# Prologue of the pair-tile pipeline: tile 0 taken out of the generic tile routines and tile 1's input work moved ahead on the tensor, scalar and vector engines

A Trainium2 kernel in raw Bass, reviewed for correctness before it was run.

## The reference

~~~python
import numpy as np
import jax
import jax.numpy as jnp
def _softmax(x, axis=-1):
    return jax.nn.softmax(x, axis=axis)
def _gelu(x):
    return jax.nn.gelu(x, approximate=True)
def _silu(x):
    return jax.nn.silu(x)
def _sigmoid(x):
    return jax.nn.sigmoid(x)
def _layernorm(x, axis=-1, eps=1e-05):
    m = jnp.mean(x, axis=axis, keepdims=True)
    v = jnp.var(x, axis=axis, keepdims=True)
    return (x - m) / jnp.sqrt(v + eps)
def _scatter_add(tgt, idx, src, axis=0):
    return tgt.at[idx].add(src)
def _segment_sum(src, seg, n):
    return jax.ops.segment_sum(src, seg, n)
kernel_name = 'mk_flamingo_gated_d1_seqx_r8_f01f62'
def setup_inputs(seed: int=0):
    np.random.seed(seed)
    _w = jnp.asarray
    def _rec_inputs():
        import jax
        import jax.numpy as jnp
        _rk = jax.random.key(seed)
        x = -0.000125 + 0.9999 * jax.random.normal(jax.random.fold_in(_rk, 1), (4, 256, 256), jnp.float32)
        _lenS = 256 - jax.random.randint(jax.random.fold_in(_rk, 7), (4,), 0, max(1, 256 // 4) + 1, jnp.int32)
        _lenS2 = 256 - jax.random.randint(jax.random.fold_in(_rk, 8), (4,), 0, max(1, 256 // 4) + 1, jnp.int32)
        fside_BxS2xS2_0 = -3.05549e-07 + 0.0199987 * jax.random.normal(jax.random.fold_in(_rk, 11), (4, 256, 256), jnp.float32)
        _ctx_1024P = jax.random.normal(jax.random.fold_in(_rk, 12), (4, 16, 128), jnp.float32)
        _ctx_1024c = jax.random.dirichlet(jax.random.fold_in(_rk, 512), 0.3 * jnp.ones((16,), jnp.float32), (4, 256))
        _ctx_1024t = jnp.einsum('bsk,bkd->bsd', _ctx_1024c, _ctx_1024P)
        _ctx_1024t = _ctx_1024t * jax.lax.rsqrt(jnp.mean(jnp.square(_ctx_1024t)) + 1e-12) * 0.953939
        ctx_1024 = 6.82029e-06 + 0.0200006 * (_ctx_1024t + 0.3 * jax.random.normal(jax.random.fold_in(_rk, 612), (4, 256, 128), jnp.float32))
        _g = jax.random.normal(jax.random.fold_in(_rk, 9001), (2, 1), jnp.float32)
        _g = jnp.sign(_g) * jnp.maximum(jnp.abs(_g), 1.0) + (_g == 0) * 1.0
        g_xattn = _g[0]
        g_ffn = _g[1]
        return (x, fside_BxS2xS2_0, ctx_1024, g_xattn, g_ffn)
    x, fside_BxS2xS2_0, ctx_1024, g_xattn, g_ffn = _rec_inputs()
    def _L0_xattn_setup():
        import jax, jax.numpy as jnp
        import numpy as np
        EPS = 1e-06
        QMAX = 127.0
        def _smooth_quant_linear(x, w):
            amax_x = jnp.max(jnp.abs(x), axis=0)
            amax_w = jnp.max(jnp.abs(w), axis=0)
            s = jnp.sqrt(jnp.maximum(amax_x, EPS) / jnp.maximum(amax_w, EPS))
            s = jnp.maximum(s, EPS)
            xs = x / s
            ws = w * s
            x_scale = jnp.maximum(jnp.max(jnp.abs(xs), axis=-1, keepdims=True), EPS) / QMAX
            w_scale = jnp.maximum(jnp.max(jnp.abs(ws), axis=-1, keepdims=True), EPS) / QMAX
            x_q = jnp.clip(jnp.round(xs / x_scale), -QMAX, QMAX)
            w_q = jnp.clip(jnp.round(ws / w_scale), -QMAX, QMAX)
            return x_q @ w_q.T * x_scale * w_scale.T
        def _expert_forward(xe, guw, dw):
            h = _smooth_quant_linear(xe, guw)
            gate, up = jnp.split(h, 2, axis=-1)
            a = jax.nn.silu(gate) * up
            return _smooth_quant_linear(a, dw)
        key = jax.random.key(seed)
        k1, k2, k3 = jax.random.split(key, 3)
        E, T, D, I = (8, 256, 256, 128)
        x = jax.random.normal(k1, (E, T, D), dtype=jnp.float32)
        gate_up_weight = jax.random.normal(k2, (E, 2 * I, D), dtype=jnp.float32) * 0.02
        down_weight = jax.random.normal(k3, (E, D, I), dtype=jnp.float32) * 0.02
        return {'x': x, 'gate_up_weight': gate_up_weight, 'down_weight': down_weight}
    _L0_xattn_all = _L0_xattn_setup()
    _L0_xattn_in = {k: v for k, v in _L0_xattn_all.items() if k in ()}
    del _L0_xattn_all
    def _L0_ffn_setup():
        import jax, jax.numpy as jnp
        import numpy as np
        B, S, H, I, E, K, R = (4, 128, 256, 896, 8, 2, 64)
        SCALING = 16.0 / 64.0
        key = jax.random.key(seed)
        ks = jax.random.split(key, 14)
        rn = lambda k, shape, sc: jax.random.normal(k, shape, jnp.float32) * sc
        x = rn(ks[0], (B, S, H), 1.0)
        expert_wealth = jnp.full((E,), 100.0, jnp.float32)
        conf_W = rn(ks[1], (E, H), 0.02)
        conf_b = ((jnp.arange(E) - E / 2.0) * 0.1).astype(jnp.float32)
        base_gate = rn(ks[2], (H, I), H ** (-0.5))
        base_up = rn(ks[3], (H, I), H ** (-0.5))
        base_down = rn(ks[4], (I, H), I ** (-0.5))
        gate_A = rn(ks[5], (E, H, R), H ** (-0.5))
        gate_B = rn(ks[6], (E, R, I), 0.01)
        up_A = rn(ks[7], (E, H, R), H ** (-0.5))
        up_B = rn(ks[8], (E, R, I), 0.01)
        down_A = rn(ks[9], (E, I, R), I ** (-0.5))
        down_B = rn(ks[10], (E, R, H), 0.01)
        return {'hidden_states': x, 'expert_wealth': expert_wealth, 'conf_W': conf_W, 'conf_b': conf_b, 'base_gate': base_gate, 'base_up': base_up, 'base_down': base_down, 'gate_A': gate_A, 'gate_B': gate_B, 'up_A': up_A, 'up_B': up_B, 'down_A': down_A, 'down_B': down_B}
    _L0_ffn_all = _L0_ffn_setup()
    _L0_ffn_in = {k: v for k, v in _L0_ffn_all.items() if k in ('expert_wealth', 'conf_W', 'conf_b', 'base_gate', 'base_up', 'base_down', 'gate_A', 'gate_B', 'up_A', 'up_B', 'down_A', 'down_B')}
    del _L0_ffn_all
    return {'x': x, 'fside_BxS2xS2_0': fside_BxS2xS2_0, 'ctx_1024': ctx_1024, 'g_xattn': g_xattn, 'g_ffn': g_ffn, 'L0_ffn_expert_wealth': _L0_ffn_in['expert_wealth'], 'L0_ffn_conf_W': _L0_ffn_in['conf_W'], 'L0_ffn_conf_b': _L0_ffn_in['conf_b'], 'L0_ffn_base_gate': _L0_ffn_in['base_gate'], 'L0_ffn_base_up': _L0_ffn_in['base_up'], 'L0_ffn_base_down': _L0_ffn_in['base_down'], 'L0_ffn_gate_A': _L0_ffn_in['gate_A'], 'L0_ffn_gate_B': _L0_ffn_in['gate_B'], 'L0_ffn_up_A': _L0_ffn_in['up_A'], 'L0_ffn_up_B': _L0_ffn_in['up_B'], 'L0_ffn_down_A': _L0_ffn_in['down_A'], 'L0_ffn_down_B': _L0_ffn_in['down_B']}
def reference(x, fside_BxS2xS2_0, ctx_1024, g_xattn, g_ffn, L0_ffn_expert_wealth, L0_ffn_conf_W, L0_ffn_conf_b, L0_ffn_base_gate, L0_ffn_base_up, L0_ffn_base_down, L0_ffn_gate_A, L0_ffn_gate_B, L0_ffn_up_A, L0_ffn_up_B, L0_ffn_down_A, L0_ffn_down_B):
    import jax
    import jax.numpy as jnp
    def _L0_xattn_ref(x, gate_up_weight, down_weight):
        import jax, jax.numpy as jnp
        import numpy as np
        EPS = 1e-06
        QMAX = 127.0
        def _smooth_quant_linear(x, w):
            amax_x = jnp.max(jnp.abs(x), axis=0)
            amax_w = jnp.max(jnp.abs(w), axis=0)
            s = jnp.sqrt(jnp.maximum(amax_x, EPS) / jnp.maximum(amax_w, EPS))
            s = jnp.maximum(s, EPS)
            xs = x / s
            ws = w * s
            x_scale = jnp.maximum(jnp.max(jnp.abs(xs), axis=-1, keepdims=True), EPS) / QMAX
            w_scale = jnp.maximum(jnp.max(jnp.abs(ws), axis=-1, keepdims=True), EPS) / QMAX
            x_q = jnp.clip(jnp.round(xs / x_scale), -QMAX, QMAX)
            w_q = jnp.clip(jnp.round(ws / w_scale), -QMAX, QMAX)
            return x_q @ w_q.T * x_scale * w_scale.T
        def _expert_forward(xe, guw, dw):
            h = _smooth_quant_linear(xe, guw)
            gate, up = jnp.split(h, 2, axis=-1)
            a = jax.nn.silu(gate) * up
            return _smooth_quant_linear(a, dw)
        return jax.vmap(_expert_forward)(x, gate_up_weight, down_weight)
    def _L0_ffn_ref(hidden_states, expert_wealth, conf_W, conf_b, base_gate, base_up, base_down, gate_A, gate_B, up_A, up_B, down_A, down_B):
        import jax, jax.numpy as jnp
        import numpy as np
        B, S, H, I, E, K, R = (4, 128, 256, 896, 8, 2, 64)
        SCALING = 16.0 / 64.0
        x = hidden_states
        conf = jax.nn.sigmoid(jnp.einsum('bsh,eh->bse', x, conf_W) + conf_b)
        bids = conf * expert_wealth
        top_bids, sel = jax.lax.top_k(bids, K)
        routing = jax.nn.softmax(top_bids, axis=-1)
        base_g = jnp.einsum('bsh,hi->bsi', x, base_gate)
        base_u = jnp.einsum('bsh,hi->bsi', x, base_up)
        out = jnp.zeros_like(x)
        for e in range(E):
            g = base_g + x @ gate_A[e] @ gate_B[e] * SCALING
            u = base_u + x @ up_A[e] @ up_B[e] * SCALING
            h = jax.nn.silu(g) * u
            oe = h @ base_down + h @ down_A[e] @ down_B[e] * SCALING
            we = jnp.sum(routing * (sel == e), axis=-1)
            out = out + we[..., None] * oe
        return out
    x = x + jnp.tanh(g_xattn[0]) * _L0_xattn_ref(_layernorm(x, axis=-1), fside_BxS2xS2_0, ctx_1024)
    x = x + jnp.tanh(g_ffn[0]) * _L0_ffn_ref(_layernorm(x, axis=-1), L0_ffn_expert_wealth, L0_ffn_conf_W, L0_ffn_conf_b, L0_ffn_base_gate, L0_ffn_base_up, L0_ffn_base_down, L0_ffn_gate_A, L0_ffn_gate_B, L0_ffn_up_A, L0_ffn_up_B, L0_ffn_down_A, L0_ffn_down_B)
    return x
_drawn_inputs = setup_inputs
def setup_inputs(seed=0):
    import zlib
    import numpy as np
    out = dict(_drawn_inputs(seed))
    spreads = {'L0_ffn_expert_wealth': (100.0, 0.6)}
    factors = {'fside_BxS2xS2_0': 5.904,
     'ctx_1024': 5.792,
     'L0_ffn_conf_W': 7.166,
     'L0_ffn_conf_b': 4.886,
     'L0_ffn_gate_A': 5.682,
     'L0_ffn_gate_B': 5.668,
     'L0_ffn_up_A': 5.858,
     'L0_ffn_up_B': 5.821,
     'L0_ffn_down_A': 5.927,
     'L0_ffn_down_B': 5.881}
    for name, (base, spread) in spreads.items():
        noise = np.random.default_rng([zlib.crc32(name.encode()), seed]).standard_normal(out[name].shape)
        drawn = base * np.exp(spread * noise) if base else spread * noise
        out[name] = jnp.asarray(drawn.astype(out[name].dtype))
    for name, factor in factors.items():
        out[name] = (out[name] * factor).astype(out[name].dtype)
    return out
~~~

## The kernel before

This version passed the check below.

Parts that the change does not touch are left out, as marked.

~~~python
from contextlib import ExitStack
import concourse.bass as bass
from concourse import mybir
ALU = mybir.AluOpType
ACT = mybir.ActivationFunctionType
F32 = mybir.dt.float32
F32R = mybir.dt.float32r
I32 = mybir.dt.int32
U32 = mybir.dt.uint32
BF16 = mybir.dt.bfloat16
AX_X = mybir.AxisListType.X
P = 128
EPS = 1e-6
LN_EPS = 1e-5
QMAX = 127.0
ROUND = 1.5 * 2.0 ** 23
BIG = 3.0e38
GE = 2
def pair_tiles(pairs, groups):
    return (pairs + groups * (P - 1)) // P
def products_of(m):
    def split_product(outs, hi, lo, whi, wlo, first, last):
        n = len(outs)
        for i in range(n):
            m.matmul(outs[i], hi, whi[i], start=first, stop=False, skip_group_check=True)
        for i in range(n):
            m.matmul(outs[i], hi, wlo[i], start=False, stop=False, skip_group_check=True)
        for i in range(n):
            ins = m.matmul(outs[i], lo, whi[i], start=False, stop=last, skip_group_check=True)
        return ins
    return split_product
def build(nc, x, fside, ctxw, g_xattn, g_ffn, wealth, conf_W, conf_b,
          base_gate, base_up, base_down, gate_A, gate_B, up_A, up_B, down_A, down_B, xn, gun, yg, out):
    NB, S, H = x.shape
    I2 = ctxw.shape[2]
    E, _, R = gate_A.shape
    I = base_gate.shape[1]
    ER = E * R
    SCALING = 16.0 / 64.0
    TB = S // P
    NT = NB * TB
    HC, EC, IC = H // P, ER // P, I // P
    IH = I // 2
    K = 2
    NG = K * NT
    PAIRS = NG * P
    G = E // GE
    GR = GE * R
    PT = pair_tiles(PAIRS, G)
    assert yg.shape[0] == PAIRS + PT * P and GR == P and NG * P == 2 * NB * S
    assert PT % 2 == 1
    assert TB == 2 and HC == 2 and I2 == P and ER == 512 and IH <= 512 and fside.shape[1] == S
    stack = ExitStack()
    with stack:
        def sem(name):
            return stack.enter_context(nc.semaphore(name))
        def sb(name, shape, dt=F32, scope=stack):
            return scope.enter_context(nc.sbuf_tensor(name, shape, dt))
        def ps(name, shape, dt=F32, scope=stack):
            return scope.enter_context(nc.psum_tensor(name, shape, dt))
        xs_all = sb("x_resid", [P, NT, H])
        ident = sb("ident", [P, P])
        identb = sb("identb", [P, P], BF16)
        WB_hi = sb("WB_hi", [P, 2, G, I], F32R)
        WB_lo = sb("WB_lo", [P, 2, G, I], F32R)
        WA_hi = sb("WA_hi", [P, HC, 2, G, GR], F32R)
        WA_lo = sb("WA_lo", [P, HC, 2, G, GR], F32R)
        WdA_hi = sb("WdA_hi", [P, IC, G, GR], F32R)
        WdA_lo = sb("WdA_lo", [P, IC, G, GR], F32R)
        WdB_hi = sb("WdB_hi", [P, G, H], F32R)
        WdB_lo = sb("WdB_lo", [P, G, H], F32R)
        RING, RW = 4, 512
        raw = sb("raw", [P, RING, RW])
        gid = sb("gid", [1, PT], I32)
        dest = sb("dest", [P, PT], I32)
        tok = sb("tok", [P, PT], I32)
        mask = sb("mask", [P, PT, GE])
        share = sb("share", [P, K, NT])
        gates = sb("gates", [P, 2])
        base_scope = ExitStack()
        Wbase_hi = sb("Wbase_hi", [P, 2, HC, I], F32R, base_scope)
        Wbase_lo = sb("Wbase_lo", [P, 2, HC, I], F32R, base_scope)
        part1 = ExitStack()
        with part1:
            def s1(name, shape, dt=F32):
                return sb(name, shape, dt, part1)
            ones = s1("ones", [P, P])
            bst = s1("bst", [P, NT, 6])
            mv = s1("mv", [P, NT, 2])
            rstd = s1("rstd", [P, NT])
            amx = s1("amx", [P, 2, NB, HC])
            s_rs = s1("s_rs", [P, 2, NB, HC])
            tmp8 = s1("tmp8", [P, NB, HC])
            am1 = s1("am1", [P, NB, 4])
            inv1 = s1("inv1", [P, NB, 4])
            sc1 = s1("sc1", [P, NB, 4])
            amx2 = s1("amx2", [P, 2, NB])
            s_rs2 = s1("s_rs2", [P, 2, NB])
            tmp4 = s1("tmp4", [P, NB])
            am2 = s1("am2", [P, NB, 4])
            inv2 = s1("inv2", [P, NB, 4])
            sc2 = s1("sc2", [P, NB, 4])
            sc2g = s1("sc2g", [P, NB, TB])
            bst2 = s1("bst2", [P, NT, 6])
            mv2 = s1("mv2", [P, NT, 2])
            rstd2 = s1("rstd2", [P, NT])
            cW = s1("cW", [E, H])
            cWT_hi = s1("cWT_hi", [P, HC, E], F32R)
            cWT_lo = s1("cWT_lo", [P, HC, E], F32R)
            rows = s1("rows", [P, 2, E])
            gin = s1("gin", [P, 2])
            warm = s1("warm", [P, 1])
            rounder = s1("rounder", [P, 2])
            bids = s1("bids", [P, NT, E])
            eq = s1("eq", [P, NT, E])
# ... lines 116 to 167 left out
        with part2:
# ... lines 169 to 175 left out
            xaT_lo = s2("xaT_lo", [P, 2, P], F32R)
            Wd_hi = s2("Wd_hi", [P, IC, H + GR], F32R)
            Wd_lo = s2("Wd_lo", [P, IC, H + GR], F32R)
            gb = s2("gb", [P, I])
            hbuf = s2("hbuf", [P, I])
            hT_hi = s2("hT_hi", [P, IC, P], F32R)
            hT_lo = s2("hT_lo", [P, IC, P], F32R)
            zb = s2("zb", [P, GE, R])
            zT_hi = s2("zT_hi", [P, P], F32R)
# ... lines 185 to 194 left out
        with psum:
            A = [ps(f"bank{i}", [P, 512], F32, psum) for i in range(8)]
# ... lines 197 to 230 left out
        s_logit, s_sig, s_bids, s_route, s_dif, s_share = sem("s_logit"), sem("s_sig"), sem("s_bids"), sem("s_route"), sem("s_dif"), sem("s_share")
        s_zero, s_warm, s_rounder = sem("s_zero"), sem("s_warm"), sem("s_rounder")
        s_before, s_onesb, s_iota = sem("s_before"), sem("s_onesb"), sem("s_iota")
        s_before0 = sem("s_before0")
# ... lines 235 to 255 left out
        def add_rows(source, hi, lo):
            for i in range(2):
                cols = slice(i * IH, (i + 1) * IH)
                add([(view(len(chunks))[:, 0:IH], source[:, cols])], hi[:, cols], lo[:, cols], IH)
        for gu, w in enumerate((base_gate, base_up)):
            for c in range(HC):
                add_rows(w[c * P:(c + 1) * P, :], Wbase_hi[:, gu, c, :], Wbase_lo[:, gu, c, :])
        CH_BASE = len(chunks)
        for c in range(HC):
            for gu, w in enumerate((gate_A, up_A)):
                add([(view(len(chunks)).rearrange("p (e r) -> p e r", e=E), w[:, c * P:(c + 1) * P, :].rearrange("e h r -> h e r"))],
                    WA_hi[:, c, gu].rearrange("p g r -> p (g r)"), WA_lo[:, c, gu].rearrange("p g r -> p (g r)"), ER)
        CH_A = len(chunks)
        for gu, w in enumerate((gate_B, up_B)):
            for g in range(G):
                add_rows(w[GE * g:GE * (g + 1)].rearrange("e r i -> (e r) i"), WB_hi[:, gu, g, :], WB_lo[:, gu, g, :])
        CH_B = len(chunks)
        for c in range(IC):
            add([(view(len(chunks)).rearrange("p (e r) -> p e r", e=E), down_A[:, c * P:(c + 1) * P, :].rearrange("e i r -> i e r"))],
                WdA_hi[:, c].rearrange("p g r -> p (g r)"), WdA_lo[:, c].rearrange("p g r -> p (g r)"), ER)
        CH_DA = len(chunks)
# ... lines 277 to 286 left out
        NCH = len(chunks)
# ... lines 288 to 290 left out
        PRE = NT - 2
# ... lines 292 to 432 left out
        def _(act):
# ... lines 434 to 474 left out
            act.wait_ge(s_rounder, 2)
            a.activation(warm[:, :], ones[:, 0:1], ACT.Silu).then_inc(s_warm, 1)
            for step in range(NB + 2):
                if step < NB:
# ... lines 479 to 491 left out
            for b in range(NB):
                act.wait_ge(s_deq1, b + 1)
                a.activation(hq[:, b % 2, :, 0:I2], hq[:, b % 2, :, 0:I2], ACT.Silu).then_inc(s_sg, 1)
            act.wait_ge(d_small, 80)
            a.activation(gates[:, :], gin[:, :], ACT.Tanh).then_inc(s_gate, 1)
            split(3)
            act.wait_ge(s_ratio2, 1)
# ... lines 499 to 522 left out
            for b in range(NB):
# ... lines 524 to 527 left out
                split(2)
            def base_out(t):
                for gu, (made, copied, pp) in enumerate(((s_bg, s_bgc, pG), (s_bu, s_buc, pU))):
                    act.wait_ge(made, t + 1)
                    if t >= 2 and gu == 0:
                        act.wait_ge(d_bn[t % 2], 16 * (t // 2))
                    elif t == 0 and gu == 0:
                        act.wait_ge(s_x1, NB)
                    a.copy(brow[:, t % 2, gu].rearrange("p (a i) -> p a i", a=2), pp[:, :, 0:IH]).then_inc(copied, 1)
                act.wait_ge(s_bgc, t + 1)
                act.wait_ge(s_buc, t + 1)
                a.dma_start(gun[t * P:(t + 1) * P, :], brow[:, t % 2].rearrange("p a i -> p (a i)")).then_inc(d_bn[t % 2], 16)
            x2_hi(NB - 1)
            base_out(0)
            for b in range(NB):
                act.wait_ge(s_confT, b + 1)
# ... lines 544 to 546 left out
            split(2)
            base_out(1)
            split(2)
            base_out(2)
            act.wait_ge(s_dif, 1)
            a.activation(share[:, 0, :], dif[:, :], ACT.Sigmoid).then_inc(s_share, 1)
            a.activation(share[:, 1, :], dif[:, :], ACT.Sigmoid, scale=-1.0).then_inc(s_share, 1)
            for t in range(3, PRE):
                split(3)
                base_out(t)
            split(CH_1)
            act.wait_ge(s_plan, 1)
            act.wait_ge(d_xn, 16 * NB)
            act.wait_ge(s_share, 3)
            def x_hi(j):
                act.wait_ge(s_xT, j + 1)
                if not (isinstance(j, int) and j == 0):
                    act.wait_ge(s_A, j)
                if isinstance(j, int) and j == 1:
                    act.wait_ge(s_direct, 1)
                a.copy(xT_hi[:, :, :].rearrange("p c q -> p (c q)"), pX[:, 0:H]).then_inc(s_xhi, 1)
            def xa_hi(j, first=False):
                act.wait_ge(s_xaT, j + 1)
                if not first:
                    act.wait_ge(s_u, j)
                a.copy(xaT_hi[:, :, :].rearrange("p a q -> p (a q)"), pX[:, H:H + 2 * P]).then_inc(s_xahi, 1)
            def group(j):
                src = gid[0:1, j:j + 1] if isinstance(j, int) else gid[0:1, bass.ds(j, 1)]
                return act.value_load(src, min_val=0, max_val=G - 1)
            def down_A_group(j, i, g):
                if isinstance(j, int) and j == 0:
                    act.wait_ge(s_wlo, CH_DA)
                else:
                    act.wait_ge(s_down, j)
                to, w = ((Wd_hi, WdA_hi), (Wd_lo, WdA_lo))[i]
                a.copy(to[:, :, H:H + GR], w[:, :, bass.ds(g, 1), :].rearrange("p c a r -> p c (a r)")).then_inc(s_Wd, 1)
            def silu(j):
                act.wait_ge(s_gadd, j + 1)
                a.activation(gb[:, :], gb[:, :], ACT.Silu).then_inc(s_silu, 1)
            def h_hi(j, first=False):
                act.wait_ge(s_hT, j + 1)
                if not first:
                    act.wait_ge(s_down, j)
                a.copy(hT_hi[:, :, :].rearrange("p c q -> p (c q)"),
                       pT[:, :, :].rearrange("p a q -> p (a q)")[:, 0:I]).then_inc(s_hhi, 1)
            def z_hi(j, first=False):
                act.wait_ge(s_zT, j + 1)
                if not first:
                    act.wait_ge(s_y, j)
                a.copy(zT_hi[:, :], pX[:, 0:P]).then_inc(s_zhi, 1)
            def tile(j, back=True, back2=True, back3=True, last=False):
                if back:
                    g = group(j - 1)
                    h_hi(j - 1, not back2)
                if back2:
                    z_hi(j - 2, not back3)
                if back:
                    down_A_group(j - 1, 0, g)
                    down_A_group(j - 1, 1, g)
                if not last:
                    x_hi(j + 1)
                silu(j)
                if not last:
                    xa_hi(j + 1)
            x_hi(0)
            base_out(PRE)
            xa_hi(0, first=True)
            for t in range(PRE + 1, NT):
                base_out(t)
            for i in range(2):
                act.wait_ge(d_bn[i], 16 * NT // 2)
            split(NCH - CH_1, NCH)
            tile(0, back=False, back2=False)
            tile(1, back2=False)
            tile(2, back3=False)
            with act.Fori(3, PT - 1) as j:
                tile(j)
            tile(PT - 1, last=True)
            g = group(PT - 1)
            h_hi(PT - 1)
            z_hi(PT - 2)
            down_A_group(PT - 1, 0, g)
            down_A_group(PT - 1, 1, g)
            z_hi(PT - 1)
            for t in range(NT):
                act.wait_ge(d_rows[t // TB], 16 * K)
                a.activation(yr[:, 1, t, :], yr[:, 1, t, :], ACT.Copy, scale=share[:, 1, t:t + 1]).then_inc(s_second, 1)
        @block.vector
        def _(dve):
            v = nc.vector
            chains = [0]
            s_chain = sem("s_chain")
            def link(ins):
                ins.then_inc(s_chain, 1)
                chains[0] += 1
                dve.wait_ge(s_chain, chains[0])
            for t in range(NT):
                dve.wait_ge(d_x[t // TB], 16)
                v.bn_stats(bst[:, t, :], xs_all[:, t, :]).then_inc(s_stat, 1)
            for t in range(NT):
                dve.wait_ge(s_stat, t + 1)
                ins = v.bn_aggr(mv[:, t, :], bst[:, t, :])
            link(ins)
            v.tensor_scalar(mv[:, :, 1], mv[:, :, 1], LN_EPS, None, ALU.add).then_inc(s_var, 1)
            for b in range(NB):
                dve.wait_ge(s_wT, b + 1)
                v.tensor_reduce(amx[:, 1, b, :], A[4 + b][:, :].rearrange("p (c s) -> p c s", c=HC), AX_X, ALU.max,
                                apply_absolute_value=True).then_inc(s_wamax, 1)
            dve.wait_ge(s_std, 1)
            v.reciprocal(rstd[:, :], rstd[:, :]).then_inc(s_rstd, 1)
# ... lines 657 to 660 left out
            for b in range(NB):
                dve.wait_ge(s_xT1, b + 1)
                v.tensor_reduce(amx[:, 0, b, :], A[b][:, :].rearrange("p (c s) -> p c s", c=HC), AX_X, ALU.max,
                                apply_absolute_value=True).then_inc(s_xamax, 1)
            dve.wait_ge(s_xamax, NB)
            dve.wait_ge(s_wamax, NB)
# ... lines 667 to 671 left out
            for b in range(NB):
                dve.wait_ge(s_cT, b // 2 + 1)
                v.tensor_reduce(amx2[:, 1, b:b + 1], A[6 + b // 2][:, (b % 2) * S:(b % 2 + 1) * S], AX_X, ALU.max,
                                apply_absolute_value=True).then_inc(s_camax, 1)
            dve.wait_ge(s_sq, 1)
            v.tensor_scalar(s_rs[:, 1], s_rs[:, 1], EPS, None, ALU.max).then_inc(s_srs, 1)
# ... lines 678 to 680 left out
            def smooth(b):
# ... lines 682 to 687 left out
                dve.wait_ge(s_smooth, 2 * b + 2)
                v.tensor_reduce(am1[:, b, :], q1[:, :, b, :], AX_X, ALU.max, apply_absolute_value=True).then_inc(s_am1, 1)
                dve.wait_ge(s_am1, b + 1)
                scales(am1[:, b, :], inv1[:, b, :], sc1[:, b, :], s_inv1, b)
# ... lines 692 to 723 left out
            for b in range(NB):
                dve.wait_ge(s_aT, b + 1)
                ins = v.tensor_reduce(amx2[:, 0, b:b + 1], A[b][:, 0:S], AX_X, ALU.max, apply_absolute_value=True)
            link(ins)
            dve.wait_ge(s_camax, NB)
# ... lines 729 to 734 left out
            def smooth2(b):
                dve.wait_ge(s_bc2, b + 1)
                dve.wait_ge(d_c, 16 * NB)
                link(v.tensor_tensor(q2[:, b].rearrange("p (w j) q -> p w j q", w=2), q2[:, b].rearrange("p (w j) q -> p w j q", w=2),
                                     A[b][:, 0:2 * I2].rearrange("p (w q) -> p w q", w=2).unsqueeze(2).to_broadcast([P, 2, 2, I2]),
                                     ALU.mult))
                link(v.tensor_reduce(am2[:, b, :], q2[:, b], AX_X, ALU.max, apply_absolute_value=True))
                scales(am2[:, b, :], inv2[:, b, :], sc2[:, b, :], s_inv2, b)
                dve.wait_ge(s_inv2, b + 1)
                v.tensor_scalar(sc2g[:, b, :], sc2[:, b, 0:2], gates[:, 0:1], None, ALU.mult).then_inc(s_sc2g, 1)
            dve.wait_ge(s_a, NB)
            dve.wait_ge(s_gate, 1)
# ... lines 747 to 829 left out
            CNT = NG * G
# ... lines 831 to 870 left out
            dve.wait_ge(s_share, 2)
            v.tensor_scalar(share[:, :, :], share[:, :, :], gates[:, 1:2], None, ALU.mult).then_inc(s_share, 1)
            dve.wait_ge(s_plan, 1)
            dve.wait_ge(s_share, 3)
            dve.wait_ge(d_xn, 16 * NB)
            def x_lo(j):
                dve.wait_ge(s_xhi, j + 1)
                v.tensor_tensor(xT_lo[:, :, :].rearrange("p c q -> p (c q)"), pX[:, 0:H],
                                xT_hi[:, :, :].rearrange("p c q -> p (c q)"), ALU.subtract).then_inc(s_xlo, 1)
            def mask_of(j, a):
# ... lines 881 to 883 left out
                return m_.unsqueeze(1).unsqueeze(3).to_broadcast([P, a, GE, R])
            def xa_mask(j, first=False):
                dve.wait_ge(s_A, j + 1)
                if not first:
                    dve.wait_ge(s_xaT, j)
                v.tensor_tensor(xa[:, :, :, :], pX[:, H:2 * H].rearrange("p (a e r) -> p a e r", a=2, e=GE), mask_of(j, 2),
                                ALU.mult).then_inc(s_xac, 1)
            def z_mask(j, first=False):
                dve.wait_ge(s_down, j + 1)
                if not first:
                    dve.wait_ge(s_zT, j)
                v.tensor_tensor(zb[:, :, :], pY[:, H:H + GR].rearrange("p (e r) -> p e r", e=GE), mask_of(j, 1),
                                ALU.mult).then_inc(s_zc, 1)
            def xa_lo(j):
                dve.wait_ge(s_xahi, j + 1)
                v.tensor_tensor(xaT_lo[:, :, :].rearrange("p a q -> p (a q)"), pX[:, H:H + 2 * P],
                                xaT_hi[:, :, :].rearrange("p a q -> p (a q)"), ALU.subtract).then_inc(s_xalo, 1)
            def halves(ap):
                return ap.rearrange("p (a i) -> p a i", a=2)
            def g_add(j, slot, first=False):
                dve.wait_ge(s_g, j + 1)
                if first:
# ... lines 906 to 909 left out
                v.tensor_tensor(halves(gb[:, :]), pG[:, :, 0:IH], halves(bin_[:, slot, 0, :]), ALU.add).then_inc(s_gadd, 1)
            def u_add(j, slot, first=False):
                dve.wait_ge(s_u, j + 1)
                if first:
# ... lines 914 to 916 left out
                v.tensor_tensor(halves(hbuf[:, :]), pU[:, :, 0:IH], halves(bin_[:, slot, 1, :]), ALU.add).then_inc(s_uadd, 1)
            def h_mul(j):
                dve.wait_ge(s_silu, j + 1)
                dve.wait_ge(s_uadd, j + 1)
                v.tensor_tensor(hbuf[:, :], hbuf[:, :], gb[:, :], ALU.mult).then_inc(s_h, 1)
            def h_lo(j):
                dve.wait_ge(s_hhi, j + 1)
                v.tensor_tensor(hT_lo[:, :, :].rearrange("p c q -> p (c q)"),
                                pT[:, :, :].rearrange("p a q -> p (a q)")[:, 0:I],
                                hT_hi[:, :, :].rearrange("p c q -> p (c q)"), ALU.subtract).then_inc(s_hlo, 1)
            def z_lo(j):
                dve.wait_ge(s_zhi, j + 1)
                v.tensor_tensor(zT_lo[:, :], pX[:, 0:P], zT_hi[:, :], ALU.subtract).then_inc(s_zlo, 1)
            def y_copy(j, first=False):
                dve.wait_ge(s_y, j + 1)
                if not first:
                    dve.wait_ge(d_y, 16 * j)
                v.tensor_copy(yb[:, :], pY[:, 0:H]).then_inc(s_yc, 1)
            def tile(j, slot, back=True, back2=True, back3=True, last=False):
                if back2:
                    z_lo(j - 2)
                if back:
                    h_lo(j - 1)
                if back2:
                    y_copy(j - 2, not back3)
                g_add(j, slot, not back)
                if not last:
                    x_lo(j + 1)
                u_add(j, slot, not back)
                h_mul(j)
                if not last:
                    xa_mask(j + 1)
                    xa_lo(j + 1)
                if back:
                    z_mask(j - 1, not back2)
            x_lo(0)
            xa_mask(0, True)
            xa_lo(0)
            for i in range(2):
                dve.wait_ge(d_bn[i], 16 * NT // 2)
            tile(0, 0, back=False, back2=False)
            tile(1, 1, back2=False)
            tile(2, 0, back3=False)
            tile(3, 1)
            with dve.Fori(4, PT - 2, 2) as j:
                tile(j, 0)
                tile(j + 1, 1)
            tile(PT - 1, (PT - 1) % 2, last=True)
            z_lo(PT - 2)
            h_lo(PT - 1)
            y_copy(PT - 2)
            z_mask(PT - 1)
            z_lo(PT - 1)
            y_copy(PT - 1)
            for b in range(NB):
                dve.wait_ge(d_rows[b], 16 * K)
                for t in range(TB * b, TB * (b + 1)):
                    v.scalar_tensor_tensor(out=xs_all[:, t, :], in0=yr[:, 0, t, :], scalar=share[:, 0, t:t + 1],
                                           in1=xs_all[:, t, :], op0=ALU.mult, op1=ALU.add).then_inc(s_out1, 1)
                if b % 2:
                    dve.wait_ge(s_out1, TB * (b + 1))
                    dve.wait_ge(s_second, TB * (b + 1))
                    bt = slice(TB * b, TB * (b + 1))
                    v.tensor_tensor(xs_all[:, bt, :], xs_all[:, bt, :], yr[:, 1, bt, :], ALU.add).then_inc(s_sum[b], 1)
        @block.tensor
        def _(pe):
            m = nc.tensor
            pe.wait_ge(s_ident, 1)
            pe.wait_ge(s_identb, 1)
            pe.wait_ge(s_ones, 1)
            for b in range(NB):
                pe.wait_ge(d_w[b], 16)
                for c in range(HC):
                    for j in range(TB):
                        ins = m.transpose(A[4 + b][:, c * S + j * P:c * S + (j + 1) * P], q1[:, 2 + j, b, c * P:(c + 1) * P], ident[:, :])
                ins.then_inc(s_wT, 1)
            for b in range(NB):
# ... lines 994 to 1006 left out
            for b in range(NB):
                for w in range(2):
                    pe.wait_ge(s_diag, 2 * b + w + 1)
                    m.matmul(factors_bank(b, w)[:, w * H:(w + 1) * H], ones[:, :], diag[:, 2 * w:2 * w + 2, :].rearrange("p a q -> p (a q)"),
                             start=True, stop=True).then_inc(s_bc, 1)
            pe.wait_ge(s_camax, NB)
            def products1(b):
# ... lines 1014 to 1021 left out
            for b in range(NB):
# ... lines 1023 to 1034 left out
                if b >= 2:
                    pe.wait_ge(s_wrow, b - 1)
                m.matmul(A[6 + b % 2][:, 0:S], ones[:, :], diag[:, 0:2, :].rearrange("p a q -> p (a q)"), start=True, stop=True).then_inc(s_wbc, 1)
            products1(NB - 1)
            pe.wait_ge(s_wrow, NB)
# ... lines 1040 to 1045 left out
            for b in range(NB):
                pe.wait_ge(s_diag2, b + 1)
                m.matmul(A[b][:, 0:2 * I2], ones[:, :], diag[:, 0:2, :].rearrange("p a q -> p (a q)"), start=True, stop=True).then_inc(s_bc2, 1)
            def products2(b):
                pe.wait_ge(s_q2T, b + 1)
                if b >= 2:
                    pe.wait_ge(s_deq2, b - 1)
                for j in range(TB):
                    ins = m.matmul(A[4 + b % 2][:, j * H:(j + 1) * H], q2T[:, b % 2, 0, j * P:(j + 1) * P], q2T[:, b % 2, 1, :],
                                   start=True, stop=True)
                ins.then_inc(s_mm2, 1)
            for b in range(NB):
# ... lines 1058 to 1066 left out
                if b >= 2:
                    pe.wait_ge(s_crow, b - 1)
                m.matmul(A[6 + b % 2][:, 0:S], ones[:, :], diag[:, 0:2, :].rearrange("p a q -> p (a q)"), start=True, stop=True).then_inc(s_cbc, 1)
            products2(NB - 1)
            pe.wait_ge(d_small, 80)
# ... lines 1072 to 1085 left out
            def x2_T(b):
# ... lines 1087 to 1094 left out
                ins.then_inc(s_x2Tp, 1)
            def base_product(gu, c, x_hi, x_lo, last):
                pp = (pG, pU)[gu]
                return split_product([pp[:, i, 0:IH] for i in range(2)], x_hi, x_lo,
                                     [Wbase_hi[:, gu, c, i * IH:(i + 1) * IH] for i in range(2)],
                                     [Wbase_lo[:, gu, c, i * IH:(i + 1) * IH] for i in range(2)], c == 0, last)
            def base(t):
                b, q = t // TB, slice((t % TB) * P, (t % TB + 1) * P)
                for gu, (made, copied) in enumerate(((s_bg, s_bgc), (s_bu, s_buc))):
                    if t >= 1:
                        pe.wait_ge(copied, t)
                    for c in range(HC):
                        if t == 0:
                            pe.wait_ge(s_wlo, 2 * (gu * HC + c + 1))
                        ins = base_product(gu, c, x2T_hi[:, b, c, q], x2T_lo[:, b, c, q], c == HC - 1)
                    ins.then_inc(made, 1)
            for b in range(NB):
# ... lines 1112 to 1128 left out
            CNT = NG * G
            pf = pickb[:, :, :].rearrange("p g e -> p (g e)")
            m.matmul(A[7][:, 0:CNT], beforeb[:, :], pf, start=True, stop=True)
            for d in range(1, NG):
                m.matmul(A[7][:, d * G:CNT], onesb[:, :], pf[:, 0:CNT - d * G], start=False, stop=True, skip_group_check=True)
            for g in range(NG):
                ins = m.matmul(A[7][:, CNT:CNT + G], onesb[:, :], pickb[:, g, :], start=False, stop=(g == NG - 1), skip_group_check=True)
            ins.then_inc(s_rank, 1)
            base(2)
# ... lines 1138 to 1143 left out
            ins.then_inc(s_sorted, 1)
            for t in range(4, PRE):
                base(t)
            pe.wait_ge(s_plan, 1)
            def group(j):
                src = gid[0:1, j:j + 1] if isinstance(j, int) else gid[0:1, bass.ds(j, 1)]
                return pe.value_load(src, min_val=0, max_val=G - 1)
            def x_T(j, first=False):
                pe.wait_ge(d_xin, 16 * (j + 1))
                for c in range(HC):
                    ins = m.transpose(pX[:, c * P:(c + 1) * P], xin[:, c * P:(c + 1) * P], ident[:, :])
                ins.then_inc(s_xT, 1)
            def project_A(j, e, first=False):
                pe.wait_ge(s_xlo, j + 1)
                for c in range(HC):
# ... lines 1159 to 1161 left out
                ins.then_inc(s_A, 1)
            def xa_T(j):
                pe.wait_ge(s_xac, j + 1)
                for gu in range(2):
                    ins = m.transpose(pX[:, H + gu * P:H + (gu + 1) * P], xa[:, gu].rearrange("p e r -> p (e r)"), ident[:, :])
                ins.then_inc(s_xaT, 1)
            def expand_B(j, gu, halves_, e, first=False):
                if halves_[0] == 0:
                    if gu == 0:
                        pe.wait_ge(s_xalo, j + 1)
                    if first:
                        pe.wait_ge(s_wlo, CH_B)
                    else:
                        pe.wait_ge((s_gadd, s_uadd)[gu], j)
                pp = (pG, pU)[gu]
                for i in halves_:
                    wsl = [w[:, gu, bass.ds(e, 1), i * IH:(i + 1) * IH].rearrange("p a w -> p (a w)") for w in (WB_hi, WB_lo)]
                    ins = split_product([pp[:, i, 0:IH]], xaT_hi[:, gu, :], xaT_lo[:, gu, :], [wsl[0]], [wsl[1]], not first, True)
                if i == 1:
                    ins.then_inc((s_g, s_u)[gu], 1)
            def h_T(j, first=False):
                pe.wait_ge(s_h, j + 1)
                if not first:
                    pe.wait_ge(s_hlo, j)
                for c in range(IC):
                    ins = m.transpose(pT[:, c // 4, (c % 4) * P:(c % 4 + 1) * P], hbuf[:, c * P:(c + 1) * P], ident[:, :])
                ins.then_inc(s_hT, 1)
            def down_products(j, chunks_, first=False):
                if chunks_[0] == 0:
                    pe.wait_ge(s_hlo, j + 1)
                    pe.wait_ge(s_Wd, 2 * (j + 1))
                    if first:
                        pe.wait_ge(s_wlo, NCH)
                    else:
                        pe.wait_ge(s_yc, j)
                        pe.wait_ge(s_zc, j)
                for c in chunks_:
                    ins = split_product([pY[:, 0:H + GR]], hT_hi[:, c, :], hT_lo[:, c, :],
                                        [Wd_hi[:, c, :]], [Wd_lo[:, c, :]], c == 0, c == IC - 1)
                if c == IC - 1:
                    ins.then_inc(s_down, 1)
            def z_T(j):
                pe.wait_ge(s_zc, j + 1)
                m.transpose(pX[:, 0:P], zb[:, :, :].rearrange("p e r -> p (e r)"), ident[:, :]).then_inc(s_zT, 1)
            def down_B_products(j, e):
                pe.wait_ge(s_zlo, j + 1)
                wsl = [w[:, bass.ds(e, 1), :].rearrange("p a w -> p (a w)") for w in (WdB_hi, WdB_lo)]
                split_product([pY[:, 0:H]], zT_hi[:, :], zT_lo[:, :], [wsl[0]], [wsl[1]], False, True).then_inc(s_y, 1)
            def tile(j, back=True, back2=True, last=False):
                e = group(j)
                expand_B(j, 0, (0,), e, not back)
                if back2:
                    z_T(j - 2)
                expand_B(j, 0, (1,), e, not back)
                expand_B(j, 1, (0,), e, not back)
                if back2:
                    down_B_products(j - 2, group(j - 2))
                expand_B(j, 1, (1,), e, not back)
                if not last:
                    x_T(j + 1)
                if back:
                    down_products(j - 1, range(0, 3), not back2)
                if not last:
                    project_A(j + 1, group(j + 1))
                if back:
                    down_products(j - 1, range(3, IC - 1), not back2)
                if not last:
                    xa_T(j + 1)
                if back:
                    down_products(j - 1, range(IC - 1, IC), not back2)
                h_T(j, not back)
            x_T(0)
            base(PRE)
            pe.wait_ge(s_wlo, CH_A)
            project_A(0, group(0))
            base(PRE + 1)
            xa_T(0)
            for gu, copied in enumerate((s_bgc, s_buc)):
                pe.wait_ge(copied, NT)
                for c in range(HC):
                    ins = base_product(gu, c, xT_hi[:, c, :], xT_lo[:, c, :], False)
            ins.then_inc(s_direct, 1)
            tile(0, back=False, back2=False)
            tile(1, back2=False)
            tile(2)
            tile(3)
            with pe.Fori(4, PT - 2, 2) as j:
                tile(j)
                tile(j + 1)
            tile(PT - 1, last=True)
            z_T(PT - 2)
            down_B_products(PT - 2, group(PT - 2))
            down_products(PT - 1, range(IC))
            z_T(PT - 1)
            down_B_products(PT - 1, group(PT - 1))
_INS = ['x', 'fside_BxS2xS2_0', 'ctx_1024', 'g_xattn', 'g_ffn', 'L0_ffn_expert_wealth', 'L0_ffn_conf_W', 'L0_ffn_conf_b',
        'L0_ffn_base_gate', 'L0_ffn_base_up', 'L0_ffn_base_down', 'L0_ffn_gate_A', 'L0_ffn_gate_B', 'L0_ffn_up_A',
        'L0_ffn_up_B', 'L0_ffn_down_A', 'L0_ffn_down_B']
def kernel(**inputs):
    import numpy as _np
    import concourse.bacc as _bacc
    from concourse import mybir as _mybir
    from concourse.bass_utils import run_bass_kernel_spmd as _run
    nc = _bacc.Bacc("TRN2", target_bir_lowering=False, num_devices=1)
    arrays, args = {}, []
    for name in _INS:
        a = _np.ascontiguousarray(inputs[name])
        arrays[f"in_{name}_dram"] = a
        args.append(nc.dram_tensor(f"in_{name}_dram", a.shape, _mybir.dt.from_np(a.dtype), kind="ExternalInput").ap())
    shape = inputs['x'].shape
    tokens, pairs = shape[0] * shape[1], 2 * shape[0] * shape[1]
    tiles = pair_tiles(pairs, inputs['L0_ffn_gate_A'].shape[0] // GE)
    for name, rows, cols in (("normed", tokens, shape[2]), ("base_products", tokens, 2 * inputs['L0_ffn_base_gate'].shape[1]),
                             ("results", pairs + 128 * tiles, shape[2])):
        args.append(nc.dram_tensor(name, [rows, cols], _mybir.dt.float32, kind="Internal").ap())
    args.append(nc.dram_tensor("out_0_dram", shape, _mybir.dt.from_np(_np.dtype('float32')), kind="ExternalOutput").ap())
    build(nc, *args)
    r = _run(nc, [arrays], core_ids=[0])
    return r.results[0]["out_0_dram"]
~~~

## The change

The start of the expert pipeline is written out by hand so that tile 1's transpose, projection and mask overlap the direct base products and expansion of tile 0. ScalarE drains the last two base rows back to back and loads the Silu table early through a scratch activation into `warm2`. It then copies tile 1's transposed input before it splits the remaining weights. TensorE moves `h_T(0)` into tile 1, so it no longer waits for tile 0's activation at the end of tile 0.

~~~diff
--- before.py
+++ after.py
@@ -75,8 +75,9 @@
         dest = sb("dest", [P, PT], I32)
         tok = sb("tok", [P, PT], I32)
         mask = sb("mask", [P, PT, GE])
         share = sb("share", [P, K, NT])
+        warm2 = sb("warm2", [P, 1])
         gates = sb("gates", [P, 2])
         base_scope = ExitStack()
         Wbase_hi = sb("Wbase_hi", [P, 2, HC, I], F32R, base_scope)
         Wbase_lo = sb("Wbase_lo", [P, 2, HC, I], F32R, base_scope)
@@ -608,16 +609,18 @@
                 silu(j)
                 if not last:
                     xa_hi(j + 1)
             x_hi(0)
-            base_out(PRE)
+            for t in range(PRE, NT):
+                base_out(t)
             xa_hi(0, first=True)
-            for t in range(PRE + 1, NT):
-                base_out(t)
+            a.activation(warm2[:, :], gates[:, 0:1], ACT.Silu).then_inc(s_warm, 1)
+            x_hi(1)
             for i in range(2):
                 act.wait_ge(d_bn[i], 16 * NT // 2)
             split(NCH - CH_1, NCH)
-            tile(0, back=False, back2=False)
+            silu(0)
+            xa_hi(1)
             tile(1, back2=False)
             tile(2, back3=False)
             with act.Fori(3, PT - 1) as j:
                 tile(j)
@@ -951,11 +954,16 @@
                     z_mask(j - 1, not back2)
             x_lo(0)
             xa_mask(0, True)
             xa_lo(0)
+            x_lo(1)
             for i in range(2):
                 dve.wait_ge(d_bn[i], 16 * NT // 2)
-            tile(0, 0, back=False, back2=False)
+            g_add(0, 0, True)
+            xa_mask(1)
+            u_add(0, 0, True)
+            h_mul(0)
+            xa_lo(1)
             tile(1, 1, back2=False)
             tile(2, 0, back3=False)
             tile(3, 1)
             with dve.Fori(4, PT - 2, 2) as j:
@@ -1206,31 +1214,30 @@
             def down_B_products(j, e):
                 pe.wait_ge(s_zlo, j + 1)
                 wsl = [w[:, bass.ds(e, 1), :].rearrange("p a w -> p (a w)") for w in (WdB_hi, WdB_lo)]
                 split_product([pY[:, 0:H]], zT_hi[:, :], zT_lo[:, :], [wsl[0]], [wsl[1]], False, True).then_inc(s_y, 1)
-            def tile(j, back=True, back2=True, last=False):
+            def tile(j, back2=True, last=False):
                 e = group(j)
-                expand_B(j, 0, (0,), e, not back)
+                expand_B(j, 0, (0,), e)
                 if back2:
                     z_T(j - 2)
-                expand_B(j, 0, (1,), e, not back)
-                expand_B(j, 1, (0,), e, not back)
+                expand_B(j, 0, (1,), e)
+                expand_B(j, 1, (0,), e)
                 if back2:
                     down_B_products(j - 2, group(j - 2))
-                expand_B(j, 1, (1,), e, not back)
+                expand_B(j, 1, (1,), e)
+                if not back2:
+                    h_T(0, True)
                 if not last:
                     x_T(j + 1)
-                if back:
-                    down_products(j - 1, range(0, 3), not back2)
+                down_products(j - 1, range(0, 3), not back2)
                 if not last:
                     project_A(j + 1, group(j + 1))
-                if back:
-                    down_products(j - 1, range(3, IC - 1), not back2)
+                down_products(j - 1, range(3, IC - 1), not back2)
                 if not last:
                     xa_T(j + 1)
-                if back:
-                    down_products(j - 1, range(IC - 1, IC), not back2)
-                h_T(j, not back)
+                down_products(j - 1, range(IC - 1, IC), not back2)
+                h_T(j)
             x_T(0)
             base(PRE)
             pe.wait_ge(s_wlo, CH_A)
             project_A(0, group(0))
@@ -1239,10 +1246,16 @@
             for gu, copied in enumerate((s_bgc, s_buc)):
                 pe.wait_ge(copied, NT)
                 for c in range(HC):
                     ins = base_product(gu, c, xT_hi[:, c, :], xT_lo[:, c, :], False)
+                if gu == 0:
+                    x_T(1)
             ins.then_inc(s_direct, 1)
-            tile(0, back=False, back2=False)
+            e = group(0)
+            expand_B(0, 0, (0, 1), e, True)
+            project_A(1, group(1))
+            expand_B(0, 1, (0, 1), e, True)
+            xa_T(1)
             tile(1, back2=False)
             tile(2)
             tile(3)
             with pe.Fori(4, PT - 2, 2) as j:
~~~

## The check

The check is the build for the chip, then a run in the instruction-level simulator with its race detector on. The run must end, and the outputs must be finite and agree with the reference within bounds. The ways it can end:

A. it passes
B. a data race: two accesses to the same memory (SBUF, PSUM or DRAM) that nothing orders, a PSUM bank conflict among them
C. a semaphore race: a wait that different increments can meet, or an increment or clear that is not ordered with a wait and can change what the wait sees
D. deadlock or hang: instructions wait on each other for ever, whether the build finds the cycle, the simulator stops, or the run times out
E. NaN or inf turns up in an output or on the way
F. wrong values: finite, but they differ from the reference by more than the check allows
G. a read of memory that was never written or still holds another tile's data, or an access out of bounds
H. the build refuses the kernel: no space, an operand or instruction that the hardware rules do not allow, or a check of the builder such as low-precision accumulation
I. the chip stops the program with an error

## The review, before the run

Numbers used: NT=8, PRE=6, PT=19, IC=7. `pX` is one 2 KiB bank. Columns 0:256 hold the transposed input, and columns 256:512 hold the projection and then its transpose.

**1. Bank `pX`, the least trusted place.**
- TensorE now runs `xa_T(0)`, waits `copied >= NT` on `s_bgc`, issues twelve direct matmuls into `pG`, then `x_T(1)`, which writes `pX[:, 0:256]`.
- The readers of `xa_T(0)`'s result are `xa_hi(0)` on ScalarE and `xa_lo(0)` on VectorE. Both read `pX[:, H:H + 2 * P]`, the other half of the same bank in all four quadrants.
- In the old order, `expand_B(0, 0, ...)` waited `s_xalo >= 1` before `x_T(1)`. In the new order that wait comes after it.
- `x_T(1)` itself waits only for `d_xin >= 32`. The last ScalarE event TensorE has seen is `s_bgc = 8`, from the first half of `base_out(7)`. ScalarE now runs `xa_hi(0)` after both `base_out` calls, so `s_bgc` says nothing about it. `s_buc` is waited for only at `gu == 1`, after `x_T(1)`, and also precedes `xa_hi(0)`.
- The gather that raises `d_xin` is not shown. It has to wait for `x_T(0)`, but has no evident reason to wait for `s_xahi` or `s_xalo`.
- The columns are disjoint, so no value is overwritten. The Trainium skill ("PSUM — Partial Sum Buffer") says that a TensorE write and another engine's read in one bank and quadrant collide even at disjoint columns.
- By estimate, twelve 448-column matmuls take about 2.2 µs, while the second copy, `xa_hi(0)` and `xa_lo(0)` take about 2 µs. Timing may separate them, but no semaphore does.
- The steady loop keeps the rule: `expand_B` waits for `s_xalo` before `z_T` or `x_T` touches `pX`, and `down_B_products` waits for `s_zlo` before `x_T`.

**2. Deadlock.**
- ScalarE's `x_hi(1)` now precedes `split(NCH - CH_1, NCH)` and needs `s_xT >= 2`, so it needs the second gather.
- The engine that makes the low halves is outside the visible code. If it finishes the chunks after `CH_1` before issuing that gather, a cycle forms. A gather issued early has none.
- Visible waits close. `x_hi(1)` needs `s_direct`, which needs `s_buc = 8`, already given. `project_A(1)` needs `s_xlo = 2`, from `x_lo(1)` after `x_hi(1)`. `expand_B(0, 1)` then raises `s_u` for `xa_hi(1)`.
- `h_T(0, True)` sits after `expand_B(1, ...)`, which needs only `s_gadd`, `s_uadd >= 1` and `s_xalo >= 2`. ScalarE's `h_hi(0)` and VectorE's `h_lo(0)` come after those, so there is no cycle.

**3. Counts.** `s_xT`, `s_xhi`, `s_xlo`, `s_A`, `s_xac`, `s_xaT`, `s_g`, `s_u`, `s_h` and `s_hT` still advance once per tile, in order. `s_direct` attaches to the last `gu == 1` product.

**4. Reuse, safe.**
- `xT_hi` is overwritten after `s_A >= 1` and `s_direct >= 1`. `xT_lo` follows through `s_xhi >= 2`.
- `xa` is rewritten after `s_xaT >= 1`.
- `xaT_hi` is rewritten after `s_u >= 1`.
- `project_A(1)` overwrites the upper half of `pX` after `expand_B(0, 0)` waited for `s_xalo`.
- `pT` is rewritten by `h_T(1)` after `s_hlo >= 1`.

**5. `warm2`.** It has its own storage. It reads `gates`, whose write is ordered through `s_gate`, VectorE's `share` multiply and `s_share >= 3`. The extra `s_warm` increment comes from the same engine, later in order. `warm2` holds four bytes per partition.

**6. Accumulation and numerics, safe.** The direct products leave partial sums in `pG` and `pU`, and `expand_B(..., True)` adds with `start=False`. `x_T(1)` clears written-bits only in `pX`, where no group is open. Operands and weight slices are unchanged, and `tile`'s new signature matches every call.

Chances: A 0.27, B 0.56, C 0.02, D 0.10, E 0.01, F 0.01, G 0.01, H 0.01, I 0.01.

Forecast: B

## The result

The version failed with a data race.

~~~text
PsumBankConflict: PSUM bank conflict (core 0): Activation READ(pX) and the earlier PE WRITE(pX) both use PSUM bank 7, partitions 0-31, and nothing orders them: the earlier instruction is PE instruction #454 and engine Activation is only synchronized with PE instructions through #440. Two engines may not access one 2048-byte PSUM bank within the same 32-partition quadrant at the same time, reads included and whether or not their bytes overlap (here partitions 0-127 on PE and 0-127 on Activation): the bank is one single-ported RAM per partition and the hardware does not arbitrate. On trn2 the NEFF runs to completion and NRT reports TRAINIUM_NC_ERROR_TYPE_PSUM_COLLISION (NRT_EXEC_COMPLETED_WITH_ERR, code 1004), a colliding read can return corrupted data and a colliding Activation or DVE write is mostly dropped; measured for every pairing of a PE write, an Activation read or write and a DVE read or write in one block, clean across quadrants and across banks. Order the two with a semaphore wait, or put them on different banks. (neuron-cc's scheduler fences such pairs, in a pass concourse does not run; Tile serializes the accesses to each PSUM bank.)
Prior Instruction I-2425 :  PE Matmult out=[dt.float32@pX_set+128:[[512, 128], [1, 128]]] in=[dt.float32@ident_set:[[128, 128], [1, 128]], dt.float32@xin_set+128:[[256, 128], [1, 128]]] start_tensor_calc=True stop_tensor_calc=True is_transpose=True tile_size=(128, 128) tile_position=(0, 0)  update:S[s_xT]++1
Current Instruction I-892 : ACT TensorCopy wait:S[s_xaT]>=1 out=[dt.float32r@xaT_hi_set:[[256, 128], [1, 256]]] in=[dt.float32@pX_set+256:[[512, 128], [1, 256]]]  update:S[s_xahi]++1
  Fil
~~~

## The repair

A later version passed the same check. Against the failing version:

~~~diff
--- before.py
+++ after.py
@@ -1241,21 +1241,21 @@
             base(PRE)
             pe.wait_ge(s_wlo, CH_A)
             project_A(0, group(0))
             base(PRE + 1)
             xa_T(0)
             for gu, copied in enumerate((s_bgc, s_buc)):
                 pe.wait_ge(copied, NT)
                 for c in range(HC):
                     ins = base_product(gu, c, xT_hi[:, c, :], xT_lo[:, c, :], False)
-                if gu == 0:
-                    x_T(1)
             ins.then_inc(s_direct, 1)
+            pe.wait_ge(s_xalo, 1)
+            x_T(1)
             e = group(0)
             expand_B(0, 0, (0, 1), e, True)
             project_A(1, group(1))
             expand_B(0, 1, (0, 1), e, True)
             xa_T(1)
             tile(1, back2=False)
             tile(2)
             tile(3)
             with pe.Fori(4, PT - 2, 2) as j:
~~~

## Why

`pX` is one PSUM bank with two uses at this point in the kernel. Columns 0:256 take the transposed input, and columns 256:512 take the projection and then its transpose. For tile 0, `xa_T(0)` fills the upper half. `xa_hi(0)` on ScalarE and then `xa_lo(0)` on VectorE read it through `pX[:, H:H + 2 * P]`.

The change puts this inside the direct products, right after the twelve matmuls into `pG`:

`if gu == 0:` / `x_T(1)`

`x_T(1)` writes `pX[:, 0:256]` and waits only for `d_xin`. In the old order it came after all the `expand_B` calls of `tile(0, back=False, back2=False)`. `expand_B(0, 0, ...)` had by then waited for `s_xalo >= 1`, and `xa_lo(0)` itself waits for `s_xahi`. Both reads were therefore finished. In the failing version that wait comes after `x_T(1)`.

By the visible waits, the latest ScalarE event that TensorE has seen is `s_bgc >= 8`, the first copy of `base_out(7)`. ScalarE now runs both `base_out` calls before `xa_hi(0, first=True)`, so that event precedes the read. In the old ScalarE order `xa_hi(0)` stood before `base_out(7)`, so the same wait would have covered it. `xa_lo(0)` on VectorE would still have been uncovered (not run).

The tool's numbers agree. `xa_hi(0)` waits `S[s_xaT]>=1`, raised by the last transpose of `xa_T(0)`. If that is PE #440 and waits are not counted, two chunks of six matmuls take #441 to #452. The two transposes of `x_T(1)` are then #453 and #454. The message names #454, a transpose from `xin_set+128` into `pX_set+128` that raises `s_xT`, which is the second transpose of `x_T(1)`. The reader is the copy of 256 columns from `pX_set+256` into `xaT_hi`, which is `xa_hi(0)`. The columns are disjoint but the bank and the quadrants are the same.

The message also closes a point the visible code leaves open. If the second gather waited for `s_xahi`, this write could not come before the copy.

In the repair, `pe.wait_ge(s_xalo, 1)` before `x_T(1)` is the cure. It orders the write after `xa_lo(0)` and, through `s_xahi`, after `xa_hi(0)`. It is a real order and not a silenced check, and it also covers the VectorE pair, which the message does not mention.

Moving `x_T(1)` below the `gu == 1` products is not what creates the order. It keeps those products from standing behind the new wait. The wait alone, placed directly before `x_T(1)` where the failing version has it, should also do (not run). It closes no visible cycle, because all that `xa_hi(0)` and `xa_lo(0)` need from TensorE, up to `xa_T(0)`, was issued earlier.

The `warm2` activation, VectorE's hand-written tile 0, the new `tile` signature and the move of `h_T(0, True)` are unchanged in the passing version, so none of them is a fault under this check. The ScalarE reorder is also unchanged; its part in the fault was to remove an incidental order.

The run stops at the first conflict. It does not show whether the VectorE pair would have been reported next, nor whether the two accesses overlap in time.

## On a chip

It can do harm on a chip. The Trainium skill's page "PSUM — Partial Sum Buffer" reports that a TensorE write overlapping a ScalarE or VectorE read in one bank and quadrant, even at disjoint columns, ends the run with status 1004 and mostly gives the reader wrong data. Whether the two overlap in a given run depends on timing, which nothing shown measures.

## The review in hindsight

The review named the fault and the letter. The deciding step was asking what TensorE knows of ScalarE at `x_T(1)`: the wait on `s_bgc` is met by the first half of `base_out(7)`, and `xa_hi(0)` now follows both `base_out` calls. It also saw that the `s_xalo` wait in `expand_B` had moved behind the write, and that disjoint columns do not help within one bank.

One step was weak, the estimate behind "Timing may separate them, but no semaphore does." The estimate of 2.2 µs against 2 µs has the reads finish just before the write, while the message lists the PE write as the earlier access. It assumed a matmul rate for these operands and left out the `a.dma_start(gun...)` that ScalarE issues before `xa_hi(0)`. The check asks for an order and not for a time, so this estimate was no ground for any part of the 0.27 on a pass.

The gather's own waits were rightly left open, since those lines are left out.

## What to carry to other kernels

When a PSUM write is hoisted past other work, list the waits it used to stand behind and see which of them guarded readers of the same bank, including readers of other columns and on every engine. A wait inside a helper called later, such as `s_xalo` in `expand_B`, no longer protects the hoisted write. When another engine's stream is reordered in the same change, check again what each of its semaphore values still implies. A count that once came after a read may now come before it.
